# A change to a kernel

A Trainium2 kernel in raw Bass. Each change is traced through the code before it is run; then its result is given, and at the end why.

## The kernel

This version passes the check below. Parts that the changes do not touch are left out, as marked.

~~~python
from contextlib import ExitStack
import concourse.bass as bass
from concourse import mybir
ALU = mybir.AluOpType
ACT = mybir.ActivationFunctionType
AX = mybir.AxisListType
F32 = mybir.dt.float32
F32R = mybir.dt.float32r
P = 128
SEQ = 64
D = 256
C = D // P
BLK = 512
TPB = BLK // P
SPB = BLK // SEQ
CW = 4
PADDED = SEQ + CW - 1
SCALE = 1.0 / 16.0
EPS = 1e-5
GOLDEN_CENTER = 0.36787944117144233
GOLDEN_LOWER = 0.21231792754821915
GOLDEN_UPPER = 0.5
ATANH_TERMS = 9
class Tally:
    def __init__(self, sem, per_block, base=0):
        self.sem, self.per_block, self.base = sem, per_block, base
    def start(self, eng):
        eng.sem_inc(self.sem, self.base)
    def at(self, b, k):
        return b * self.per_block + (k + self.base)
    def before(self, b):
        return self.at(b, 0)
def decoder_kernel(nc, x, ctx_t, w_xy_d, w_qko_d, w_stage1, w_stage2, channel_vecs, w_experts, temperature, out):
    tokens = x.shape[0]
    NB = tokens // BLK
    NT = tokens // P
    E = w_experts.shape[0]
    WE = w_experts.shape[2]
    STEPS = NB
    PAIR = 2 * STEPS
    EARLY = 3
    x_tiles = x.rearrange("(t p) d -> p t d", p=P)
    out_tiles = out.rearrange("(t p) d -> p t d", p=P)
    with ExitStack() as stack:
        def sb(name, shape, dt=F32):
            return stack.enter_context(nc.sbuf_tensor(name, shape, dt))
        def sem(name):
            return stack.enter_context(nc.semaphore(name))
        def tally(name, per_block):
            return Tally(sem(name), per_block)
        def loop_tally(name, per_step):
            return Tally(sem(name), per_step, base=1)
        x_all = sb("x_all", [P, NT, D])
        x3t_hi = sb("x3t_hi", [P, C, tokens], F32R)
# ... lines 55 to 73 left out
        vec = sb("vec", [P, C, 8])
# ... lines 75 to 78 left out
        inv_temp = sb("inv_temp", [P, 1])
# ... lines 80 to 88 left out
        x1t_hi, x1t_lo, x2t_hi, x2t_lo = h_hi[:, 0], h_lo[:, 0], h_hi[:, 1], h_lo[:, 1]
# ... lines 90 to 92 left out
        sig = sb("sig", [P, 2, C, BLK])
# ... lines 94 to 96 left out
        mult = sb("mult", [P, C, BLK])
# ... lines 98 to 111 left out
        inside, dist, zone, golden, fallback, rank = (sb(n, [P, TPB, E]) for n in (
            "inside", "dist", "zone", "golden", "fallback", "rank"))
# ... lines 114 to 118 left out
        banks = [stack.enter_context(nc.psum_tensor(f"bank{n}", [P, BLK], F32)) for n in range(8)]
        pT = banks[0:2]
        pA = banks[2:4]
# ... lines 122 to 155 left out
        gate_done = tally("gate_done", 4)
        gate_taken = tally("gate_taken", 4)
# ... lines 158 to 172 left out
        v_taken = tally("v_taken", 4)
        score_done = tally("score_done", 2)
        max_done = tally("max_done", 4)
        sub_done = tally("sub_done", 4)
        exp_done = tally("exp_done", 2)
        sum_done = tally("sum_done", 2)
        pv_done = tally("pv_done", 2)
        x2_done = tally("x2_done", TPB)
        router_done = tally("router_done", 1)
        route_step = tally("route_step", 26)
        route_act = tally("route_act", 3)
        split3 = tally("x3_split", 2 * C)
        gu_done = loop_tally("gate_up_done", C)
        silu_done = loop_tally("silu_done", C)
        hraw_done = loop_tally("h_done", C)
        hhi_done = loop_tally("h_hi_done", C)
        hlo_done = loop_tally("h_lo_done", C)
        down_done = loop_tally("down_done", 2)
        acc_done = loop_tally("acc_done", TPB)
        whi_done = loop_tally("w_hi_done", 1)
        wlo_done = loop_tally("w_lo_done", 1)
        QKO, EXPERT0 = 0, 1
        R_LOGIT, R_DIST = 1, 3
        SETUP_STEPS = 7 + ATANH_TERMS + 4
        def gu_banks(n, f):
            if isinstance(n, int) and n < EARLY:
                return banks[2], banks[3]
            return banks[2 * f], banks[2 * f + 1]
        def down_bank(half):
            return banks[4 + half]
        block = stack.enter_context(nc.Block())
        @block.sync
        def _(sp_eng):
            sp_eng.dma_start(x_all[:, 0:TPB, :], x_tiles[:, 0:TPB, :]).then_inc(s_x0, 16)
            sp_eng.dma_start(w_raw[:, 0:C * 2 * D], w_xy_d).then_inc(s_wxy_in, 16)
            sp_eng.dma_start(ctxt[:], ctx_t[0]).then_inc(s_ctx, 16)
            sp_eng.dma_start(x_all[:, TPB:, :], x_tiles[:, TPB:, :]).then_inc(s_xrest, 16)
            sp_eng.wait_ge(s_wxy_lo, 1)
            sp_eng.dma_start(w_raw[:], w_qko_d).then_inc(s_landed, 16)
            sp_eng.wait_ge(wlo_done.sem, wlo_done.before(EXPERT0))
            sp_eng.wait_ge(s_wvo, C)
            sp_eng.dma_start(w_raw[:], w_experts[0]).then_inc(s_landed, 16)
            for b in range(1, NB):
                if b > 0:
                    sp_eng.wait_ge(ctx_lo.sem, ctx_lo.before(b))
                if b > 0:
                    sp_eng.wait_ge(score_done.sem, score_done.before(b))
                sp_eng.dma_start(ctxt[:], ctx_t[b]).then_inc(s_ctx, 16)
            with sp_eng.Fori(1, E) as e:
                sp_eng.wait_ge(wlo_done.sem, wlo_done.before(EXPERT0 + e))
                sp_eng.dma_start(w_raw[:], w_experts[bass.ds(e, 1)].rearrange("o p n -> (o p) n"))\
                    .then_inc(s_landed, 16)
            for b in range(NB):
                sp_eng.wait_ge(acc_done.sem, acc_done.at((E - 1) * STEPS + b, TPB))
                sp_eng.dma_start(out_tiles[:, TPB * b:TPB * b + TPB, :],
                                 x_all[:, TPB * b:TPB * b + TPB, :]).then_inc(s_out, 16)
            sp_eng.wait_ge(s_out, 16 * NB)
        @block.gpsimd
        def _(pool):
# ... lines 232 to 238 left out
            def split_landed(landing, n, hi, lo):
                pool.wait_ge(s_landed, landing * 16 + 16)
                pool.sem_inc(pool_passed, 1)
                pool.tensor_copy(hi, w_raw[:, 0:n]).then_inc(whi_done.sem, 1)
                pool.wait_ge(whi_done.sem, whi_done.at(landing, 1))
                pool.tensor_tensor(lo, w_raw[:, 0:n], hi.bitcast(F32), ALU.subtract).then_inc(wlo_done.sem, 1)
            def split_expert(e, parity):
                split_landed(EXPERT0 + e, WE, w_hi[:, parity, :], w_lo[:, parity, :])
            def inverse_deviation(n, b):
                pool.wait_ge(ln_stats[n].sem, ln_stats[n].at(b, TPB + 2))
                pool.tensor_tensor(rstd[:, n, :], var_eps[:, n, :], exponent[:], ALU.pow).then_inc(ln_rstd[n].sem, 1)
            def input_gate(b):
                for c in range(C):
                    pool.wait_ge(conv_step.sem, conv_step.at(b, CW * (c + 1)))
                    pool.wait_ge(gate_taken.sem, gate_taken.at(b, 2 * c + 1))
                    if b > 0:
                        pool.wait_ge(scan_step.sem, scan_step.before(b))
                    pool.tensor_tensor(gated[:, c, :], xc[:, c, :], sig[:, 0, c, :], ALU.mult)\
                        .then_inc(gated_done.sem, 1)
# ... lines 258 to 267 left out
            def split_x3(b):
                cols = slice(BLK * b, BLK * b + BLK)
                for c in range(C):
                    pool.wait_ge(t_hi[2].sem, t_hi[2].at(b, c + 1))
                    pool.tensor_copy(x3t_hi[:, c, cols], x3t[:, c, :]).then_inc(split3.sem, 1)
                for c in range(C):
                    pool.wait_ge(split3.sem, split3.at(b, c + 1))
                    pool.tensor_tensor(x3t_lo[:, c, cols], x3t[:, c, :], x3t_hi[:, c, cols].bitcast(F32),
                                       ALU.subtract).then_inc(split3.sem, 1)
            def split_h(n, parity):
                for f in range(C):
                    pool.wait_ge(hraw_done.sem, hraw_done.at(n, f + 1))
                    pool.wait_ge(hhi_done.sem, hhi_done.at(n, f + 1))
                    pool.tensor_tensor(h_lo[:, parity, f, :], h_raw[parity][:, f, :],
                                       h_hi[:, parity, f, :].bitcast(F32), ALU.subtract).then_inc(hlo_done.sem, 1)
            def next_expert(e, parity):
                pool.wait_ge(down_done.sem, down_done.at((e - 1) * STEPS - 1, 2))
                split_expert(e, parity)
            pool.memset(xr_pad[:], 0.0).then_inc(s_const, 1)
# ... lines 287 to 309 left out
                    pool.wait_ge(k_done.sem, k_done.at(NB - 1, C))
                    pool.wait_ge(v_done.sem, v_done.at(NB - 1, 2))
                    split_expert(1, 1)
                    split_h(0, 0)
                if i >= 1:
                    inverse_deviation(2, i - 1)
            split_h(1, 1)
            split_x3(NB - 1)
            split_h(2, 0)
            with pool.Fori(0, E // 2 - 1) as pair:
                for j in range(EARLY, EARLY + PAIR):
                    split_h(pair * PAIR + j, j % 2)
                    if j % STEPS == 0:
                        next_expert(pair * 2 + 1 + j // STEPS, (j // STEPS + 1) % 2)
            for n in range((E - 2) * STEPS + EARLY, E * STEPS):
                split_h(n, n % 2)
        @block.scalar
        def _(act):
            for t in (silu_done, hhi_done):
                t.start(act)
            act.dma_start(vec[:], channel_vecs).then_inc(s_vec, 16)
            act.dma_start(temp[:], temperature.partition_broadcast(P)).then_inc(s_vec, 16)
            act.dma_start(w1[:], w_stage1).then_inc(s_w1, 16)
            act.dma_start(w2[:], w_stage2).then_inc(s_w2, 16)
# ... lines 334 to 337 left out
            def copy_out(b, psum, dst, ready, k, taken):
                act.wait_ge(ready.sem, ready.at(b, k + 1))
                act.activation(dst, psum, ACT.Copy).then_inc(taken.sem, 1)
            def take_t(n, b, dst):
                for c in range(C):
                    copy_out(b, pT[c][:], dst[:, c, :], t_done[n], c, t_hi[n])
            def take_xr(b):
                act.wait_ge(s_const, 2)
                if b > 0:
                    act.wait_ge(conv_step.sem, conv_step.before(b))
                for c in range(C):
                    copy_out(b, pA[c][:].rearrange("p (s t) -> p s t", s=SPB), xr_pad[:, c, :, CW - 1:PADDED],
                             xr_done, c, xr_taken)
            def gelus(b):
                if b > 0:
                    act.wait_ge(scan_step.sem, scan_step.before(b))
                for c in range(C):
                    act.wait_ge(y_done.sem, y_done.at(b, c + 1))
                    act.activation(gelu_y[:, c, :], pA[c][:], ACT.Gelu).then_inc(y_taken.sem, 1)
            def sigmoids(b):
                if b > 0:
                    act.wait_ge(gated_done.sem, gated_done.before(b))
                for c in range(C):
                    for g in range(2):
                        act.wait_ge(gate_done.sem, gate_done.at(b, 2 * c + g + 1))
                        act.activation(sig[:, g, c, :], pA[g][:], ACT.Sigmoid,
                                       bias=vec[:, c, 5 + g:6 + g]).then_inc(gate_taken.sem, 1)
            def decays(b):
                act.wait_ge(s_setup, SETUP_STEPS)
                if b > 0:
                    act.wait_ge(scan_step.sem, scan_step.before(b))
                act.wait_ge(gate_taken.sem, gate_taken.at(b, 4))
                for c in range(C):
                    act.activation(a[:, c, :], sig[:, 1, c, :], ACT.Exp,
                                   scale=neg_decay[:, c:c + 1]).then_inc(decay_done.sem, 1)
                for c in range(C):
                    act.wait_ge(decay_done.sem, decay_done.at(b, c + 1))
                    act.activation(mult[:, c, :], a[:, c, :], ACT.Square).then_inc(square_done.sem, 1)
            def tanhs(b):
                for c in range(C):
                    act.activation(tnh[:, c, :], sig[:, 1, c, :], ACT.Tanh,
                                   scale=decay[:, c:c + 1]).then_inc(decay_done.sem, 1)
            def roots(b):
                for c in range(C):
                    act.wait_ge(multsq_done.sem, multsq_done.at(b, c + 1))
                    act.activation(mult[:, c, :], tnh[:, c, :], ACT.Sqrt).then_inc(sqrt_done.sem, 1)
            def take_v(b, n):
                copy_out(b, pB[n % 2][:].rearrange("p (t d) -> p t d", t=2),
                         (v_ctx, v_new)[n // 2][:, 2 * (n % 2):2 * (n % 2) + 2, :], v_done, n, v_taken)
            def exponentials(b):
                for s in range(2):
                    act.wait_ge(sub_done.sem, sub_done.at(b, 4))
                    part = probs[SEQ * s:SEQ * s + SEQ, :, :, s, :]
                    act.activation(part, part, ACT.Exp, scale=SCALE).then_inc(exp_done.sem, 1)
            def take_tp(b):
                if b >= 2:
                    act.wait_ge(route_step.sem, route_step.before(b - 1))
                for n in range(2):
                    copy_out(b, pT[n][:].rearrange("p (t k q) -> p t k q", t=2, k=2),
                             probs_t[:, 2 * n:2 * n + 2, :, :], tp_done, n, tp_taken)
            def route_sigmoid(b):
                act.wait_ge(route_step.sem, route_step.at(b, R_LOGIT))
                act.activation(inside[:], inside[:], ACT.Sigmoid).then_inc(route_act.sem, 1)
            def route_exponentials(b):
                act.wait_ge(route_step.sem, route_step.at(b, R_DIST))
                act.activation(golden[:], dist[:], ACT.Exp, scale=-10.0).then_inc(route_act.sem, 1)
                act.activation(fallback[:], dist[:], ACT.Exp, scale=-1.0 / 0.3).then_inc(route_act.sem, 1)
            def silu(n, f, parity):
                act.wait_ge(gu_done.sem, gu_done.at(n, f + 1))
                act.activation(silu_g[:, parity, f, :], gu_banks(n, f)[0][:], ACT.Silu).then_inc(silu_done.sem, 1)
            def round_h(n, parity):
                for f in range(C):
                    act.wait_ge(hraw_done.sem, hraw_done.at(n, f + 1))
                    act.activation(h_hi[:, parity, f, :], h_raw[parity][:, f, :], ACT.Copy).then_inc(hhi_done.sem, 1)
            take_t(0, 0, x1t_hi)
            take_xr(0)
            for i in range(NB + 1):
                if i < NB:
                    sigmoids(i)
                if i == 0:
                    for k in range(C):
                        act.wait_ge(s_wvo, k + 1)
                        act.activation(w_vo_hi[:, k, :], pS[k][:, 0:D], ACT.Copy).then_inc(s_wvo_hi, 1)
                if i >= 1:
                    take_t(1, i - 1, x2t_hi)
                if i < NB:
                    decays(i)
                    tanhs(i)
                else:
                    silu(0, 0, 0)
                if i == 0:
                    take_t(0, 1, x1t_hi)
                if i >= 2:
                    if i > 2:
                        act.wait_ge(split3.sem, split3.before(i - 2))
                    take_t(2, i - 2, x3t)
                if i < NB:
# ... lines 435 to 465 left out
            silu(1, 1, 1)
            round_h(1, 1)
            act.wait_ge(split3.sem, split3.before(NB - 1))
            take_t(2, NB - 1, x3t)
            silu(2, 0, 0)
            silu(2, 1, 0)
            round_h(2, 0)
            route_sigmoid(NB - 1)
            route_exponentials(NB - 1)
            with act.Fori(0, E // 2 - 1) as pair:
                for j in range(EARLY, EARLY + PAIR):
                    for f in range(C):
                        silu(pair * PAIR + j, f, j % 2)
                    round_h(pair * PAIR + j, j % 2)
            for n in range((E - 2) * STEPS + EARLY, E * STEPS):
                for f in range(C):
                    silu(n, f, n % 2)
                round_h(n, n % 2)
        @block.tensor
        def _(pe):
            for t in (gu_done, down_done):
                t.start(pe)
            def product(dst, lhs, rhs, done=None):
                for k in range(C):
                    last = pe.matmul(dst, lhs(k), rhs(k), start=(k == 0), stop=(k == C - 1))
                if done is not None:
                    last.then_inc(done.sem, 1)
            def split_product(dst, lhs_hi, lhs_lo, rhs_hi, rhs_lo, done=None):
                n = 0
                for k in range(C):
                    for p, q in ((lhs_hi, rhs_hi), (lhs_hi, rhs_lo), (lhs_lo, rhs_hi)):
                        last = pe.matmul(dst, p(k), q(k), start=(n == 0), stop=(n == 3 * C - 1))
                        n += 1
                if done is not None:
                    last.then_inc(done.sem, 1)
            def transposes(n, b):
                for c in range(C):
                    for t in range(TPB):
                        if c == 0:
                            pe.wait_ge(ln_done[n].sem, ln_done[n].at(b, t + 1))
                        last = pe.transpose(pT[c][:, P * t:P * t + P], xn[n][:, t, P * c:P * c + P], ident[:])
                    last.then_inc(t_done[n].sem, 1)
# ... lines 508 to 515 left out
            def y(b):
                for n in range(C):
                    pe.wait_ge(gate_taken.sem, gate_taken.at(b, C + n + 1))
                    cols = slice(D + P * n, D + P * n + P)
                    split_product(pA[n][:], lambda k: w_xy_hi[:, k, cols], lambda k: w_xy_lo[:, k, cols],
                                  lambda k: x1t_hi[:, k, :], lambda k: x1t_lo[:, k, :], y_done)
            def gates(b, c):
                pe.wait_ge(conv_step.sem, conv_step.at(b, CW * (c + 1)))
                for g in range(2):
                    if c > 0:
                        pe.wait_ge(gate_taken.sem, gate_taken.at(b, g + 1))
                    elif b > 0:
                        pe.wait_ge(x1_done.sem, x1_done.at(b - 1, g + 1))
                    else:
                        pe.wait_ge(xr_taken.sem, xr_taken.at(b, g + 1))
                    pe.matmul(pA[g][:], w_gates[:, g, c, :], xc[:, c, :], start=True, stop=True)\
                        .then_inc(gate_done.sem, 1)
            def resid(b):
                pe.wait_ge(scan_step.sem, scan_step.at(b, 4 * C))
# ... lines 535 to 542 left out
            def queries(b):
                pe.wait_ge(t_lo[1].sem, t_lo[1].at(b, C))
                if b > 0:
                    pe.wait_ge(v_taken.sem, v_taken.before(b))
                for n in range(C):
                    cols = slice(P * n, P * n + P)
                    split_product(pB[n][:], lambda k: w_q_hi[:, k, cols], lambda k: w_q_lo[:, k, cols],
                                  lambda k: x2t_hi[:, k, :], lambda k: x2t_lo[:, k, :], q_done)
            def keys(b):
                if b > 0:
                    pe.wait_ge(x2_done.sem, x2_done.before(b))
                    pe.wait_ge(route_step.sem, route_step.at(b - 1, R_LOGIT))
                for n in range(C):
                    cols = slice(P * n, P * n + P)
                    split_product(pS[n][:], lambda k: w_k_hi[:, k, cols], lambda k: w_k_lo[:, k, cols],
                                  lambda k: x2t_hi[:, k, :], lambda k: x2t_lo[:, k, :], k_done)
            def values(b, n):
                if n < 2:
                    pe.wait_ge(ctx_lo.sem, ctx_lo.at(b, C))
                    pe.wait_ge(q_taken.sem, q_taken.at(b, n + 1))
                    hi, lo, w, wl = ctxt_hi, ctxt_lo, w_o_hi, w_o_lo
# ... lines 564 to 592 left out
            def attend(b):
                pe.wait_ge(sub_done.sem, sub_done.at(b, 4))
                pe.wait_ge(v_taken.sem, v_taken.at(b, 4))
                for t in range(TPB):
                    pe.wait_ge(tp_taken.sem, tp_taken.at(b, t // 2 + 1))
                    dst = pS[t // 2][:, D * (t % 2):D * (t % 2) + D]
                    for m, v in enumerate((v_ctx, v_new)):
                        last = pe.matmul(dst, probs_t[:, t, m, :], v[:, t, :], start=(m == 0), stop=(m == 1))
                    if t % 2:
                        last.then_inc(pv_done.sem, 1)
            def router(b):
                pe.wait_ge(t_hi[2].sem, t_hi[2].at(b, C))
                pe.wait_ge(x2_done.sem, x2_done.at(b, TPB))
                for t in range(TPB):
                    product(pS[0][:, E * t:E * t + E], lambda k: x3t[:, k, P * t:P * t + P], lambda k: w_r[:, k, :],
                            router_done if t == TPB - 1 else None)
            def gate_up(n, j, f):
                par, cols = (j // STEPS) % 2, slice(BLK * (j % STEPS), BLK * (j % STEPS) + BLK)
                for which in range(2):
                    def at(k):
                        start = (which * C + k) * D + P * f
                        return slice(start, start + P)
                    split_product(gu_banks(n, f)[which][:], lambda k: w_hi[:, par, at(k)], lambda k: w_lo[:, par, at(k)],
                                  lambda k: x3t_hi[:, k, cols], lambda k: x3t_lo[:, k, cols],
                                  gu_done if which else None)
            def gate_ups(n, j):
                for f in range(C):
                    pe.wait_ge(hraw_done.sem, hraw_done.at(n - 1, f + 1))
                    gate_up(n, j, f)
            def down(n, j):
                par = (j // STEPS) % 2
                pe.wait_ge(acc_done.sem, acc_done.before(n))
                pe.wait_ge(hlo_done.sem, hlo_done.at(n, C))
                for t in range(TPB):
                    def rows(f):
                        start = (2 * C + f) * D
                        return slice(start, start + D)
                    tile = slice(P * t, P * t + P)
                    split_product(down_bank(t // 2)[:, D * (t % 2):D * (t % 2) + D],
                                  lambda f: h_hi[:, j % 2, f, tile], lambda f: h_lo[:, j % 2, f, tile],
                                  lambda f: w_hi[:, par, rows(f)], lambda f: w_lo[:, par, rows(f)],
                                  down_done if t % 2 else None)
# ... lines 635 to 648 left out
            for i in range(NB + 1):
# ... lines 650 to 676 left out
                else:
                    pe.wait_ge(hraw_done.sem, hraw_done.at(0, 1))
                    gate_up(0, 0, 1)
                if i >= 1:
                    values(i - 1, 2)
                    probs_transpose(i - 1)
                    values(i - 1, 3)
                if i < NB - 1:
                    gates(i + 1, 0)
                elif i == NB - 1:
                    pe.wait_ge(wlo_done.sem, wlo_done.at(EXPERT0, 1))
                    pe.wait_ge(x1_done.sem, x1_done.at(NB - 1, 2))
                    gate_up(0, 0, 0)
                if i >= 1:
                    attend(i - 1)
            for n in range(1, EARLY):
                pe.wait_ge(hraw_done.sem, hraw_done.at(n - 1, C))
                gate_up(n, n, 0)
                down(n - 1, n - 1)
                pe.wait_ge(hraw_done.sem, hraw_done.at(n, 1))
                gate_up(n, n, 1)
                if n == 1:
                    transposes(2, NB - 1)
                    router(NB - 1)
            pe.wait_ge(split3.sem, split3.at(NB - 1, 2 * C))
            with pe.Fori(0, E // 2 - 1) as pair:
                for j in range(EARLY, EARLY + PAIR):
                    if j % STEPS == 0:
                        pe.wait_ge(wlo_done.sem, wlo_done.at(pair * 2 + (EXPERT0 + j // STEPS), 1))
                    gate_ups(pair * PAIR + j, j)
                    down(pair * PAIR + (j - 1), j - 1)
            for n in range((E - 2) * STEPS + EARLY, E * STEPS + 1):
                if n < E * STEPS:
                    if n % STEPS == 0:
                        pe.wait_ge(wlo_done.sem, wlo_done.at(EXPERT0 + n // STEPS, 1))
                    gate_ups(n, n)
                down(n - 1, n - 1)
        @block.vector
        def _(dve):
            for t in (hraw_done, acc_done):
                t.start(dve)
            def layernorm(n, b):
                if b > 0:
                    dve.wait_ge(t_done[n].sem, t_done[n].before(b))
                if n:
                    dve.wait_ge((x1_done, x2_done)[n - 1].sem, (x1_done, x2_done)[n - 1].at(b, (2, TPB)[n - 1]))
                for t in range(TPB):
                    dve.bn_stats(stats[:, n, t, :], x_all[:, TPB * b + t, :]).then_inc(ln_stats[n].sem, 1)
                for t in range(TPB):
                    dve.wait_ge(ln_stats[n].sem, ln_stats[n].at(b, t + 1))
                    ins = dve.bn_aggr(mv[:, n, t, :], stats[:, n, t, :])
                ins.then_inc(ln_stats[n].sem, 1)
                dve.wait_ge(ln_stats[n].sem, ln_stats[n].at(b, TPB + 1))
                dve.tensor_scalar(var_eps[:, n, :], mv[:, n, :, 1], EPS, None, ALU.add).then_inc(ln_stats[n].sem, 1)
            def normalize(n, b):
                dve.wait_ge(ln_rstd[n].sem, ln_rstd[n].at(b, 1))
                for t in range(TPB):
                    dve.tensor_scalar(xn[n][:, t, :], x_all[:, TPB * b + t, :], mv[:, n, t, 0:1], rstd[:, n, t:t + 1],
                                      ALU.subtract, ALU.mult).then_inc(ln_done[n].sem, 1)
            def rest_of_t(n, b, hi, lo):
                for c in range(C):
                    dve.wait_ge(t_hi[n].sem, t_hi[n].at(b, c + 1))
                    dve.tensor_tensor(lo[:, c, :], pT[c][:], hi[:, c, :].bitcast(F32), ALU.subtract)\
                        .then_inc(t_lo[n].sem, 1)
            def conv(b):
                if b > 0:
                    dve.wait_ge(gate_done.sem, gate_done.before(b))
                if b > 0:
                    dve.wait_ge(gated_done.sem, gated_done.before(b))
                for c in range(C):
                    dve.wait_ge(xr_taken.sem, xr_taken.at(b, c + 1))
                    view = xc[:, c, :].rearrange("p (s t) -> p s t", s=SPB)
                    for i in range(CW):
                        src = xr_pad[:, c, :, i:i + SEQ]
                        if i == 0:
                            ins = dve.tensor_scalar(view, src, vec[:, c, 0:1], vec[:, c, 4:5], ALU.mult, ALU.add)
                        else:
                            dve.wait_ge(conv_step.sem, conv_step.at(b, CW * c + i))
                            ins = dve.scalar_tensor_tensor(out=view, in0=src, scalar=vec[:, c, i:i + 1], in1=view,
                                                           op0=ALU.mult, op1=ALU.add)
                        ins.then_inc(conv_step.sem, 1)
            def multiplier_squared(b):
                for c in range(C):
# ... lines 760 to 763 left out
            def scan(b):
                if b > 0:
                    dve.wait_ge(resid_done.sem, resid_done.before(b))
                for c in range(C):
                    dve.wait_ge(square_done.sem, square_done.at(b, c + 1))
                    dve.memset(a[:, c, :].rearrange("p (s t) -> p s t", s=SPB)[:, :, 0:1], 0.0)\
                        .then_inc(scan_step.sem, 1)
                    dve.wait_ge(sqrt_done.sem, sqrt_done.at(b, c + 1))
                    dve.wait_ge(gated_done.sem, gated_done.at(b, c + 1))
                    dve.tensor_tensor(h[:, c, :], gated[:, c, :], mult[:, c, :], ALU.mult).then_inc(scan_step.sem, 1)
                    dve.wait_ge(scan_step.sem, scan_step.at(b, 4 * c + 2))
                    dve.tensor_tensor_scan(h[:, c, :], a[:, c, :], h[:, c, :], 0.0, ALU.mult, ALU.add)\
                        .then_inc(scan_step.sem, 1)
                    dve.wait_ge(scan_step.sem, scan_step.at(b, 4 * c + 3))
                    dve.wait_ge(y_taken.sem, y_taken.at(b, c + 1))
                    dve.tensor_tensor(h[:, c, :], h[:, c, :], gelu_y[:, c, :], ALU.mult).then_inc(scan_step.sem, 1)
# ... lines 780 to 785 left out
            def softmax_shift(b):
                def own(n, s):
                    return pS[n][SEQ * s:SEQ * s + SEQ, :].rearrange("p (t m s k) -> p t m s k", t=2, m=2, s=2)[:, :, :, s, :]
                for n in range(2):
                    dve.wait_ge(score_done.sem, score_done.at(b, n + 1))
                    for s in range(2):
                        dve.tensor_reduce(smax[SEQ * s:SEQ * s + SEQ, 2 * n:2 * n + 2], own(n, s), AX.XY, ALU.max)\
                            .then_inc(max_done.sem, 1)
                for n in range(2):
                    for s in range(2):
                        dve.wait_ge(max_done.sem, max_done.at(b, 2 * n + s + 1))
                        rows = slice(SEQ * s, SEQ * s + SEQ)
                        for u in range(2):
                            t = 2 * n + u
                            ins = dve.tensor_scalar(probs[rows, t, :, s, :], own(n, s)[:, u, :, :],
                                                    smax[rows, t:t + 1], None, ALU.subtract)
                        ins.then_inc(sub_done.sem, 1)
            def softmax_sum(b):
                dve.wait_ge(exp_done.sem, exp_done.at(b, 2))
# ... lines 805 to 808 left out
            def x2(b):
                dve.wait_ge(sum_done.sem, sum_done.at(b, 2))
                for t in range(TPB):
                    if t % 2 == 0:
                        dve.wait_ge(pv_done.sem, pv_done.at(b, t // 2 + 1))
                    tile = x_all[:, TPB * b + t, :]
                    dve.scalar_tensor_tensor(out=tile, in0=pS[t // 2][:, D * (t % 2):D * (t % 2) + D],
                                             scalar=sinv[:, t:t + 1], in1=tile, op0=ALU.mult, op1=ALU.add)\
                        .then_inc(x2_done.sem, 1)
            def route_logits(b):
                dve.wait_ge(router_done.sem, router_done.at(b, 1))
                dve.tensor_scalar(inside[:], pS[0][:, 0:TPB * E].rearrange("p (t e) -> p t e", t=TPB),
                                  inv_temp[:, 0:1], None, ALU.mult).then_inc(route_step.sem, 1)
            def route_distance(b):
                dve.wait_ge(route_act.sem, route_act.at(b, 1))
                dve.tensor_scalar(zone[:], inside[:], GOLDEN_CENTER, None, ALU.subtract).then_inc(route_step.sem, 1)
                dve.wait_ge(route_step.sem, route_step.at(b, 2))
                dve.scalar_tensor_tensor(out=dist[:], in0=zone[:], scalar=-1.0, in1=zone[:], op0=ALU.mult,
                                         op1=ALU.max).then_inc(route_step.sem, 1)
            def route_weights(b):
                done = [R_DIST]
                def step(ins):
                    done[0] += 1
                    ins.then_inc(route_step.sem, 1)
                    dve.wait_ge(route_step.sem, route_step.at(b, done[0]))
                def spread(v):
                    return v[:].unsqueeze(2).to_broadcast([P, TPB, E])
                dve.wait_ge(route_step.sem, route_step.at(b, R_DIST))
                step(dve.tensor_scalar(zone[:], inside[:], GOLDEN_UPPER, None, ALU.is_le))
                step(dve.scalar_tensor_tensor(out=zone[:], in0=inside[:], scalar=GOLDEN_LOWER, in1=zone[:],
                                              op0=ALU.is_ge, op1=ALU.mult))
                dve.wait_ge(route_act.sem, route_act.at(b, 3))
                step(dve.tensor_tensor(golden[:], golden[:], zone[:], ALU.mult))
                step(dve.tensor_reduce(gsum[:], golden[:], AX.X, ALU.add))
                step(dve.tensor_scalar(none_in[:], gsum[:], 1e-8, None, ALU.is_lt))
                fb_i = fallback[:].unsqueeze(3).to_broadcast([P, TPB, E, E])
                fb_j = fallback[:].unsqueeze(2).to_broadcast([P, TPB, E, E])
                step(dve.tensor_tensor(above, fb_j, fb_i, ALU.is_gt))
                step(dve.tensor_tensor(equal, fb_j, fb_i, ALU.is_equal))
                dve.wait_ge(s_const, 5)
                step(dve.tensor_tensor(equal, equal, earlier[:].unsqueeze(1).to_broadcast([P, TPB, E, E]), ALU.mult))
                step(dve.tensor_tensor(above, above, equal, ALU.add))
                step(dve.tensor_reduce(rank[:], above, AX.X, ALU.add))
                step(dve.scalar_tensor_tensor(out=fallback[:], in0=rank[:], scalar=2.0, in1=fallback[:],
                                              op0=ALU.is_lt, op1=ALU.mult))
                step(dve.tensor_reduce(fsum[:], fallback[:], AX.X, ALU.add))
                step(dve.tensor_scalar(fsum[:], fsum[:], 1e-8, None, ALU.max))
                step(dve.reciprocal(fsum[:], fsum[:]))
                step(dve.tensor_tensor(fsum[:], fsum[:], none_in[:], ALU.mult))
                step(dve.tensor_tensor(fallback[:], fallback[:], spread(fsum), ALU.mult))
                step(dve.tensor_scalar(none_in[:], none_in[:], -1.0, 1.0, ALU.mult, ALU.add))
                step(dve.tensor_tensor(golden[:], golden[:], spread(none_in), ALU.mult))
                step(dve.tensor_tensor(golden[:], golden[:], fallback[:], ALU.add))
                step(dve.tensor_reduce(gsum[:], golden[:], AX.X, ALU.add))
                step(dve.tensor_scalar(gsum[:], gsum[:], 1e-8, None, ALU.max))
                step(dve.reciprocal(gsum[:], gsum[:]))
                step(dve.tensor_tensor(combine[:, TPB * b:TPB * b + TPB, :], golden[:], spread(gsum), ALU.mult))
                assert done[0] == route_step.per_block
            def gated_up(n, f, parity):
                dve.wait_ge(silu_done.sem, silu_done.at(n, f + 1))
                dve.wait_ge(gu_done.sem, gu_done.at(n, f + 1))
                dve.tensor_tensor(h_raw[parity][:, f, :], gu_banks(n, f)[1][:], silu_g[:, parity, f, :], ALU.mult)\
                    .then_inc(hraw_done.sem, 1)
            def gated_ups(n, parity):
                dve.wait_ge(hlo_done.sem, hlo_done.before(n - 1))
                for f in range(C):
                    gated_up(n, f, parity)
            def accumulate(n, e, blk):
                dve.wait_ge(acc_done.sem, acc_done.before(n))
                for t in range(TPB):
                    if t % 2 == 0:
                        dve.wait_ge(down_done.sem, down_done.at(n, t // 2 + 1))
                    at = TPB * blk + t
                    weight = combine[:, at, e:e + 1] if isinstance(e, int) else combine[:, at, bass.ds(e, 1)]
                    dve.scalar_tensor_tensor(out=x_all[:, at, :], in0=down_bank(t // 2)[:, D * (t % 2):D * (t % 2) + D],
                                             scalar=weight, in1=x_all[:, at, :], op0=ALU.mult, op1=ALU.add)\
                        .then_inc(acc_done.sem, 1)
            dve.wait_ge(s_x0, 16)
            layernorm(0, 0)
            steps = [0]
            def setup(ins):
                steps[0] += 1
                ins.then_inc(s_setup, 1)
                dve.wait_ge(s_setup, steps[0])
            dve.wait_ge(s_vec, 32)
# ... lines 894 to 910 left out
            setup(dve.scalar_tensor_tensor(out=sp[:, 2, :], in0=sp[:, 2, :], scalar=1.0, in1=sp[:, 3, :],
                                           op0=ALU.add, op1=ALU.mult))
            setup(dve.tensor_scalar(sp[:, 4, :], vec[:, :, 7], 0.0, 8.0, ALU.max, ALU.mult))
            setup(dve.scalar_tensor_tensor(out=decay[:], in0=sp[:, 2, :], scalar=16.0, in1=sp[:, 4, :],
                                           op0=ALU.mult, op1=ALU.add))
            setup(dve.tensor_scalar(neg_decay[:], decay[:], -1.0, None, ALU.mult))
            assert steps[0] == SETUP_STEPS
            conv(0)
            for i in range(NB + 1):
                if i >= 1:
                    rest_of_t(1, i - 1, x2t_hi, x2t_lo)
                if i < NB - 1:
                    if i == 0:
                        dve.wait_ge(s_xrest, 16)
                    layernorm(0, i + 1)
                if i == 0:
                    for k in range(C):
                        dve.wait_ge(s_wvo_hi, k + 1)
                        dve.tensor_tensor(w_vo_lo[:, k, :], pS[k][:, 0:D], w_vo_hi[:, k, :].bitcast(F32),
                                          ALU.subtract).then_inc(s_wvo_lo, 1)
                if i == 0:
                    normalize(0, i + 1)
                    rest_of_t(0, i + 1, x1t_hi, x1t_lo)
                if i < NB:
                    multiplier_squared(i)
                if 0 < i < NB - 1:
                    normalize(0, i + 1)
                if i == NB:
                    gated_up(0, 0, 0)
                if i >= 3:
                    route_weights(i - 3)
                if i >= 2:
                    route_logits(i - 2)
                if i == NB:
                    route_distance(NB - 2)
                    route_weights(NB - 2)
                if i < NB:
                    scan(i)
                if 0 < i < NB - 1:
                    rest_of_t(0, i + 1, x1t_hi, x1t_lo)
                if i >= 1:
                    softmax_shift(i - 1)
                if 2 <= i < NB:
                    route_distance(i - 2)
                if i < NB - 1:
                    conv(i + 1)
                if i < NB:
                    x1(i)
                    layernorm(1, i)
                else:
                    gated_up(0, 1, 0)
                if i >= 1:
                    softmax_sum(i - 1)
                if i < NB:
                    normalize(1, i)
                if i >= 1:
                    x2(i - 1)
                    layernorm(2, i - 1)
                    normalize(2, i - 1)
            gated_up(1, 0, 1)
            accumulate(0, 0, 0)
            gated_up(1, 1, 1)
            route_logits(NB - 1)
            gated_ups(2, 0)
            accumulate(1, 0, 1)
            route_distance(NB - 1)
            route_weights(NB - 1)
            with dve.Fori(0, E // 2 - 1) as pair:
                for j in range(EARLY, EARLY + PAIR):
                    gated_ups(pair * PAIR + j, j % 2)
                    accumulate(pair * PAIR + (j - 1), pair * 2 + (j - 1) // STEPS, (j - 1) % STEPS)
            for n in range((E - 2) * STEPS + EARLY, E * STEPS + 1):
                if n < E * STEPS:
                    gated_ups(n, n % 2)
                accumulate(n - 1, (n - 1) // STEPS, (n - 1) % STEPS)
def lay_rows(w):
    return w.reshape(2, 128, -1).transpose(1, 0, 2)
def kernel(**inputs):
    import numpy as np
    import concourse.bacc as bacc
    from concourse.bass_utils import run_bass_kernel_spmd
    v = {n: np.asarray(a) for n, a in inputs.items()}
    B, S, d = v["x"].shape
    tokens = B * S
    def block_diagonal(w):
        out = np.zeros((2, 8, 16, 8, 16), w.dtype)
        for n in range(8):
            out[:, n, :, n, :] = w.reshape(2, 8, 16, 16)[:, n]
        return out.reshape(2, 128, 128).transpose(1, 0, 2)
    def flat(*parts):
        return np.ascontiguousarray(np.concatenate([p.reshape(128, -1) for p in parts], axis=1))
    def channels(a):
        return a.reshape(2, 128).T.reshape(128, 2, 1)
# ... lines 1004 to 1025 left out
    args = [nc.dram_tensor(n, a.shape, mybir.dt.from_np(a.dtype), kind="ExternalInput").ap() for n, a in arrays.items()]
    out = nc.dram_tensor("out", (tokens, d), F32, kind="ExternalOutput").ap()
# ... lines 1028 to 1031 left out
~~~

## The check

Each version is built for the chip and then run in the instruction-level simulator with its race detector on. The run must end, and the outputs must be finite and agree with the reference within bounds. A version can fail by a data race, a semaphore race, a deadlock, NaN or inf, wrong values, a read of memory that it has not written, or a refusal by the build. The simulator fills memory that was never written with NaN and refuses most reads of bytes that still belong to an earlier tile.

## Change 1, to the kernel above

~~~diff
--- before.py
+++ after.py
@@ -38,7 +38,8 @@
     WE = w_experts.shape[2]
     STEPS = NB
     PAIR = 2 * STEPS
-    EARLY = 3
+    EARLY = 2
+    LOOPED = 4
     x_tiles = x.rearrange("(t p) d -> p t d", p=P)
     out_tiles = out.rearrange("(t p) d -> p t d", p=P)
     with ExitStack() as stack:
@@ -179,7 +180,8 @@
         pv_done = tally("pv_done", 2)
         x2_done = tally("x2_done", TPB)
         router_done = tally("router_done", 1)
-        route_step = tally("route_step", 26)
+        logits_done = tally("logits_done", 1)
+        route_step = tally("route_step", 25)
         route_act = tally("route_act", 3)
         split3 = tally("x3_split", 2 * C)
         gu_done = loop_tally("gate_up_done", C)
@@ -192,7 +194,7 @@
         whi_done = loop_tally("w_hi_done", 1)
         wlo_done = loop_tally("w_lo_done", 1)
         QKO, EXPERT0 = 0, 1
-        R_LOGIT, R_DIST = 1, 3
+        R_DIST, R_RANKED = 2, 13
         SETUP_STEPS = 7 + ATANH_TERMS + 4
         def gu_banks(n, f):
             if isinstance(n, int) and n < EARLY:
@@ -316,12 +318,13 @@
             split_h(1, 1)
             split_x3(NB - 1)
             split_h(2, 0)
+            split_h(3, 1)
             with pool.Fori(0, E // 2 - 1) as pair:
-                for j in range(EARLY, EARLY + PAIR):
+                for j in range(LOOPED, LOOPED + PAIR):
                     split_h(pair * PAIR + j, j % 2)
                     if j % STEPS == 0:
                         next_expert(pair * 2 + 1 + j // STEPS, (j // STEPS + 1) % 2)
-            for n in range((E - 2) * STEPS + EARLY, E * STEPS):
+            for n in range((E - 2) * STEPS + LOOPED, E * STEPS):
                 split_h(n, n % 2)
         @block.scalar
         def _(act):
@@ -354,14 +357,13 @@
                 for c in range(C):
                     act.wait_ge(y_done.sem, y_done.at(b, c + 1))
                     act.activation(gelu_y[:, c, :], pA[c][:], ACT.Gelu).then_inc(y_taken.sem, 1)
-            def sigmoids(b):
+            def sigmoids(b, c):
                 if b > 0:
                     act.wait_ge(gated_done.sem, gated_done.before(b))
-                for c in range(C):
-                    for g in range(2):
-                        act.wait_ge(gate_done.sem, gate_done.at(b, 2 * c + g + 1))
-                        act.activation(sig[:, g, c, :], pA[g][:], ACT.Sigmoid,
-                                       bias=vec[:, c, 5 + g:6 + g]).then_inc(gate_taken.sem, 1)
+                for g in range(2):
+                    act.wait_ge(gate_done.sem, gate_done.at(b, 2 * c + g + 1))
+                    act.activation(sig[:, g, c, :], pA[g][:], ACT.Sigmoid,
+                                   bias=vec[:, c, 5 + g:6 + g]).then_inc(gate_taken.sem, 1)
             def decays(b):
                 act.wait_ge(s_setup, SETUP_STEPS)
                 if b > 0:
@@ -396,7 +398,7 @@
                     copy_out(b, pT[n][:].rearrange("p (t k q) -> p t k q", t=2, k=2),
                              probs_t[:, 2 * n:2 * n + 2, :, :], tp_done, n, tp_taken)
             def route_sigmoid(b):
-                act.wait_ge(route_step.sem, route_step.at(b, R_LOGIT))
+                act.wait_ge(logits_done.sem, logits_done.at(b, 1))
                 act.activation(inside[:], inside[:], ACT.Sigmoid).then_inc(route_act.sem, 1)
             def route_exponentials(b):
                 act.wait_ge(route_step.sem, route_step.at(b, R_DIST))
@@ -413,13 +415,15 @@
             take_xr(0)
             for i in range(NB + 1):
                 if i < NB:
-                    sigmoids(i)
+                    sigmoids(i, 0)
+                if i >= 1:
+                    take_t(1, i - 1, x2t_hi)
+                if i < NB:
+                    sigmoids(i, 1)
                 if i == 0:
                     for k in range(C):
                         act.wait_ge(s_wvo, k + 1)
                         act.activation(w_vo_hi[:, k, :], pS[k][:, 0:D], ACT.Copy).then_inc(s_wvo_hi, 1)
-                if i >= 1:
-                    take_t(1, i - 1, x2t_hi)
                 if i < NB:
                     decays(i)
                     tanhs(i)
@@ -472,12 +476,15 @@
             round_h(2, 0)
             route_sigmoid(NB - 1)
             route_exponentials(NB - 1)
+            silu(3, 0, 1)
+            silu(3, 1, 1)
+            round_h(3, 1)
             with act.Fori(0, E // 2 - 1) as pair:
-                for j in range(EARLY, EARLY + PAIR):
+                for j in range(LOOPED, LOOPED + PAIR):
                     for f in range(C):
                         silu(pair * PAIR + j, f, j % 2)
                     round_h(pair * PAIR + j, j % 2)
-            for n in range((E - 2) * STEPS + EARLY, E * STEPS):
+            for n in range((E - 2) * STEPS + LOOPED, E * STEPS):
                 for f in range(C):
                     silu(n, f, n % 2)
                 round_h(n, n % 2)
@@ -551,7 +558,7 @@
             def keys(b):
                 if b > 0:
                     pe.wait_ge(x2_done.sem, x2_done.before(b))
-                    pe.wait_ge(route_step.sem, route_step.at(b - 1, R_LOGIT))
+                    pe.wait_ge(logits_done.sem, logits_done.before(b))
                 for n in range(C):
                     cols = slice(P * n, P * n + P)
                     split_product(pS[n][:], lambda k: w_k_hi[:, k, cols], lambda k: w_k_lo[:, k, cols],
@@ -689,23 +696,25 @@
                     gate_up(0, 0, 0)
                 if i >= 1:
                     attend(i - 1)
-            for n in range(1, EARLY):
-                pe.wait_ge(hraw_done.sem, hraw_done.at(n - 1, C))
-                gate_up(n, n, 0)
-                down(n - 1, n - 1)
-                pe.wait_ge(hraw_done.sem, hraw_done.at(n, 1))
-                gate_up(n, n, 1)
-                if n == 1:
-                    transposes(2, NB - 1)
-                    router(NB - 1)
+            pe.wait_ge(hraw_done.sem, hraw_done.at(0, C))
+            gate_up(1, 1, 0)
+            down(0, 0)
+            pe.wait_ge(hraw_done.sem, hraw_done.at(1, 1))
+            gate_up(1, 1, 1)
+            transposes(2, NB - 1)
+            router(NB - 1)
+            gate_ups(2, 2)
+            down(1, 1)
             pe.wait_ge(split3.sem, split3.at(NB - 1, 2 * C))
+            gate_ups(3, 3)
+            down(2, 2)
             with pe.Fori(0, E // 2 - 1) as pair:
-                for j in range(EARLY, EARLY + PAIR):
+                for j in range(LOOPED, LOOPED + PAIR):
                     if j % STEPS == 0:
                         pe.wait_ge(wlo_done.sem, wlo_done.at(pair * 2 + (EXPERT0 + j // STEPS), 1))
                     gate_ups(pair * PAIR + j, j)
                     down(pair * PAIR + (j - 1), j - 1)
-            for n in range((E - 2) * STEPS + EARLY, E * STEPS + 1):
+            for n in range((E - 2) * STEPS + LOOPED, E * STEPS + 1):
                 if n < E * STEPS:
                     if n % STEPS == 0:
                         pe.wait_ge(wlo_done.sem, wlo_done.at(EXPERT0 + n // STEPS, 1))
@@ -818,31 +827,33 @@
             def route_logits(b):
                 dve.wait_ge(router_done.sem, router_done.at(b, 1))
                 dve.tensor_scalar(inside[:], pS[0][:, 0:TPB * E].rearrange("p (t e) -> p t e", t=TPB),
-                                  inv_temp[:, 0:1], None, ALU.mult).then_inc(route_step.sem, 1)
+                                  inv_temp[:, 0:1], None, ALU.mult).then_inc(logits_done.sem, 1)
             def route_distance(b):
                 dve.wait_ge(route_act.sem, route_act.at(b, 1))
                 dve.tensor_scalar(zone[:], inside[:], GOLDEN_CENTER, None, ALU.subtract).then_inc(route_step.sem, 1)
-                dve.wait_ge(route_step.sem, route_step.at(b, 2))
+                dve.wait_ge(route_step.sem, route_step.at(b, 1))
                 dve.scalar_tensor_tensor(out=dist[:], in0=zone[:], scalar=-1.0, in1=zone[:], op0=ALU.mult,
                                          op1=ALU.max).then_inc(route_step.sem, 1)
-            def route_weights(b):
-                done = [R_DIST]
+                dve.wait_ge(route_step.sem, route_step.at(b, R_DIST))
+                dve.tensor_scalar(zone[:], inside[:], GOLDEN_UPPER, None, ALU.is_le).then_inc(route_step.sem, 1)
+                dve.wait_ge(route_step.sem, route_step.at(b, R_DIST + 1))
+                dve.scalar_tensor_tensor(out=zone[:], in0=inside[:], scalar=GOLDEN_LOWER, in1=zone[:],
+                                         op0=ALU.is_ge, op1=ALU.mult).then_inc(route_step.sem, 1)
+            def spread(v):
+                return v[:].unsqueeze(2).to_broadcast([P, TPB, E])
+            def route_ranks(b):
+                done = [R_DIST + 2]
                 def step(ins):
                     done[0] += 1
                     ins.then_inc(route_step.sem, 1)
                     dve.wait_ge(route_step.sem, route_step.at(b, done[0]))
-                def spread(v):
-                    return v[:].unsqueeze(2).to_broadcast([P, TPB, E])
-                dve.wait_ge(route_step.sem, route_step.at(b, R_DIST))
-                step(dve.tensor_scalar(zone[:], inside[:], GOLDEN_UPPER, None, ALU.is_le))
-                step(dve.scalar_tensor_tensor(out=zone[:], in0=inside[:], scalar=GOLDEN_LOWER, in1=zone[:],
-                                              op0=ALU.is_ge, op1=ALU.mult))
+                fb_i = fallback[:].unsqueeze(3).to_broadcast([P, TPB, E, E])
+                fb_j = fallback[:].unsqueeze(2).to_broadcast([P, TPB, E, E])
                 dve.wait_ge(route_act.sem, route_act.at(b, 3))
+                dve.wait_ge(route_step.sem, route_step.at(b, R_DIST + 2))
                 step(dve.tensor_tensor(golden[:], golden[:], zone[:], ALU.mult))
                 step(dve.tensor_reduce(gsum[:], golden[:], AX.X, ALU.add))
                 step(dve.tensor_scalar(none_in[:], gsum[:], 1e-8, None, ALU.is_lt))
-                fb_i = fallback[:].unsqueeze(3).to_broadcast([P, TPB, E, E])
-                fb_j = fallback[:].unsqueeze(2).to_broadcast([P, TPB, E, E])
                 step(dve.tensor_tensor(above, fb_j, fb_i, ALU.is_gt))
                 step(dve.tensor_tensor(equal, fb_j, fb_i, ALU.is_equal))
                 dve.wait_ge(s_const, 5)
@@ -851,6 +862,13 @@
                 step(dve.tensor_reduce(rank[:], above, AX.X, ALU.add))
                 step(dve.scalar_tensor_tensor(out=fallback[:], in0=rank[:], scalar=2.0, in1=fallback[:],
                                               op0=ALU.is_lt, op1=ALU.mult))
+                assert done[0] == R_RANKED
+            def route_weights(b):
+                done = [R_RANKED]
+                def step(ins):
+                    done[0] += 1
+                    ins.then_inc(route_step.sem, 1)
+                    dve.wait_ge(route_step.sem, route_step.at(b, done[0]))
                 step(dve.tensor_reduce(fsum[:], fallback[:], AX.X, ALU.add))
                 step(dve.tensor_scalar(fsum[:], fsum[:], 1e-8, None, ALU.max))
                 step(dve.reciprocal(fsum[:], fsum[:]))
@@ -917,8 +935,6 @@
             assert steps[0] == SETUP_STEPS
             conv(0)
             for i in range(NB + 1):
-                if i >= 1:
-                    rest_of_t(1, i - 1, x2t_hi, x2t_lo)
                 if i < NB - 1:
                     if i == 0:
                         dve.wait_ge(s_xrest, 16)
@@ -937,17 +953,21 @@
                     normalize(0, i + 1)
                 if i == NB:
                     gated_up(0, 0, 0)
-                if i >= 3:
-                    route_weights(i - 3)
                 if i >= 2:
                     route_logits(i - 2)
                 if i == NB:
+                    route_ranks(NB - 3)
+                    route_weights(NB - 3)
                     route_distance(NB - 2)
+                    route_ranks(NB - 2)
                     route_weights(NB - 2)
                 if i < NB:
                     scan(i)
                 if 0 < i < NB - 1:
                     rest_of_t(0, i + 1, x1t_hi, x1t_lo)
+                if 3 <= i < NB:
+                    route_ranks(i - 3)
+                    route_weights(i - 3)
                 if i >= 1:
                     softmax_shift(i - 1)
                 if 2 <= i < NB:
@@ -966,6 +986,9 @@
                 if i >= 1:
                     x2(i - 1)
                     layernorm(2, i - 1)
+                if i < NB:
+                    rest_of_t(1, i, x2t_hi, x2t_lo)
+                if i >= 1:
                     normalize(2, i - 1)
             gated_up(1, 0, 1)
             accumulate(0, 0, 0)
@@ -974,12 +997,15 @@
             gated_ups(2, 0)
             accumulate(1, 0, 1)
             route_distance(NB - 1)
+            route_ranks(NB - 1)
+            gated_ups(3, 1)
+            accumulate(2, 0, 2)
             route_weights(NB - 1)
             with dve.Fori(0, E // 2 - 1) as pair:
-                for j in range(EARLY, EARLY + PAIR):
+                for j in range(LOOPED, LOOPED + PAIR):
                     gated_ups(pair * PAIR + j, j % 2)
                     accumulate(pair * PAIR + (j - 1), pair * 2 + (j - 1) // STEPS, (j - 1) % STEPS)
-            for n in range((E - 2) * STEPS + EARLY, E * STEPS + 1):
+            for n in range((E - 2) * STEPS + LOOPED, E * STEPS + 1):
                 if n < E * STEPS:
                     gated_ups(n, n % 2)
                 accumulate(n - 1, (n - 1) // STEPS, (n - 1) % STEPS)
~~~

### Trace

1. Hunks in diff order.
- `EARLY` 3→2 and new `LOOPED = 4`: alters `gu_banks` and the Fori ranges.
- New semaphore `logits_done`; `route_step` 26→25 per block; `R_DIST, R_RANKED = 2, 13`.
- Pool peels `split_h(3, 1)`.
- ACT: `sigmoids(b, c)` split with `take_t(1, i-1)` between the halves; `route_sigmoid` waits on `logits_done`; step 3 peeled.
- PE: `keys` waits on `logits_done`; the early steps are written out.
- DVE: the zone tests move into `route_distance`; `route_weights` is cut into ranks and weights, moved after `scan`; `rest_of_t(1, i)` moves to the end of trip i; step 3 is peeled.

2. Value of NB. The passing code waits `split3.at(NB - 1, 2 * C)` just before j=3, and peeled steps 0..2 use blocks 0..2. This fits NB=STEPS=4 and PAIR=8, used below; `NB` itself comes from input shapes not printed.

3. Do the loop bounds still cover every step? Peeled: 0..3. First trip: j=4..11, so n=4..11. Last trip has pair=E/2-2, so n ends at 4E-16+11=4E-5. The tail begins at (E-2)*4+4=4E-4. There is no gap on any of the four engines. `accumulate` covers n-1: step 2 is peeled, step 3 comes at j=4, and the tail reaches 4E-1.

4. Expert weights in the loop. PE at j=4 waits `wlo_done.at(pair * 2 + (EXPERT0 + 1), 1)`, expert 1 on trip 0; j=8 gives expert 2. Pool at j=4 runs `next_expert(2, 0)`, waiting on down of n=3; PE issues `down(3)` in j=4 after `gate_ups(4)`. Pool has already run `split_h(3, 1)`, so `hlo_done.at(3, C)` is met. Last-trip j=8 loads E-4+3=E-1. The counts agree.

5. New banks for n=2: `gu_banks(2, 0)` is now banks 0,1, that is `pT`. Could the last transposes still be unread there? PE runs `transposes(2, NB - 1)`, then `router`, whose first line is `pe.wait_ge(t_hi[2].sem, t_hi[2].at(b, C))`. That counts both ACT copies out of `pT`, and x3 has no DVE remainder read. Bank 0,1 reuse is closed by that line.

6. f=1 of n=2 takes banks 2,3, where n=1 lived. `gate_ups(2, 2)` waits `hraw_done.at(1, 2)`; that DVE product waits `silu_done.at(1, 2)`, so both readers are finished. n=3 f=0 reuses 0,1 after `hraw_done.at(2, 1)`; f=1 after `hraw_done.at(2, 2)`. Inside the Fori n is not an int, so the same alternate banks are used.

7. x3 operands. `gate_ups(2, 2)` reads block 2 before the `split3.at(NB - 1, 2 * C)` wait. Is block 2 split? ACT waits `split3.before(NB - 1)` before `take_t(2, NB - 1, x3t)`, and router waits for that copy. `gate_ups(3, 3)` follows the explicit wait. Ordered.

8. Parity buffers for step 3. `round_h(3, 1)` overwrites `h_hi[:, 1]`, last read by `down(1, 1)`. It waits `hraw_done.at(3, f+1)`; DVE runs `gated_ups(3, 1)` after `accumulate(1, 0, 1)`, which waits both `down_done` counts of n=1. `h_raw[1]` is guarded by `hlo_done.before(2)`. `silu(3)` overwrites `silu_g` parity 1 after `gu_done(3)`, which follows `hraw_done` of n=2, hence n=1's reads. Sound.

9. Cycle check in the tail. DVE: logits(3), gated_ups(2), accumulate(1), distance(3), ranks(3), gated_ups(3), accumulate(2), weights(3). PE: router, gate_ups(2), down(1), gate_ups(3), down(2). ACT: silu(2), round_h(2), sigmoid, exponentials, silu(3). Ranks need `route_act.at(3, 3)`; ACT gets there after `round_h(2)`, which needs only `gated_ups(2)`. down(2) needs accumulate(1) and Pool's `split_h(2, 0)`. Every wait points backward. Accumulate(2) reads `combine` block 2, written at i=NB; accumulate(3) follows `route_weights(3)`.

10. Counts of `route_step`. Distance makes 4. Ranks start at `R_DIST + 2`=4 and take 9 steps: 13, matching the assert. Weights take 12: 25, matching `per_block`. `route_exponentials` waits 25b+2, which needs block b-1 complete, then dist. `take_tp(b)` waits 25(b-1), blocks through b-2 complete. No constant is stale.

11. `inside` is now overwritten by `route_logits(i-2)` before `route_ranks(i-3)`. Does ranks still read it? Its ops read `golden`, `zone`, `gsum`, `fallback`, `above`, `equal`, `earlier`, `rank`; both `inside` comparisons now sit in `route_distance(i-3)`, earlier on DVE. The Trainium skill gives VectorE a strict FIFO and a start only after the pipeline empties; the hazard here is write after read, and the `ln_stats` waits of `layernorm(1, i-1)`, which DVE passes in between, cover those comparisons. `route_sigmoid(i-2)` waits `logits_done`, later still.

12. Do golden, dist or zone get lost? For i=3, DVE runs ranks(0), weights(0), then distance(1). Ranks(0) waits `route_act.at(0, 3)`, so ACT has read `dist`. ACT writes golden for block 1 only after step 27, after weights(0). `zone` is read in a waited step before distance rewrites it. At i=4: ranks(1), weights(1), distance(2), ranks(2), weights(2). Same order.

13. `above` and `equal` are views whose storage is left out. If shared with `probs_t`, ranks(i-3) follows `x2(i-2)`, which waited for attend, and precedes `take_tp(i-1)`, which waits for the block's end. Other sharing cannot be seen.

14. `keys(b)` waits `logits_done.before(b)`=b: logits of b-1 finished, the same event as before.

15. `rest_of_t(1, i)` now precedes `normalize(2, i-1)`. Does `t_hi[1]` of block i depend on that normalize? `take_t(1, i)` comes after `sigmoids(i+1, 0)`, needing `gates(i+1, 0)`, which waits on `conv(i+1)` and `x1(i)`, both earlier on DVE. The transposes need `normalize(1, i)`, also earlier. ACT takes `t(2, i-1)` only after `t(1, i)`, so `normalize(2, i-1)` is needed later. Overwriting `x2t_lo` follows `t_done[1]`, behind `values(i-1, 3)` in PE order, and MATMULs complete in program order. At i=NB the moved call is skipped, with NB-1 done in trip NB-1.

16. `take_t(1, i-1)` before `sigmoids(i, 1)`: could PE hold the transposes behind `y(i)`, which waits `gate_taken` 3 and 4? That order would be a cycle; `gates(i, 1)` ahead of them would not, since it waits only on counts 1 and 2. The lines 650-676 that place `transposes(1, ...)` are left out, so this stays open without being guessed.

17. Weighing. No printed line yields a race, lost value or wrong count. The riskiest new access is gate_up(2) into banks 0,1, closed by router's `t_hi[2]` wait. The residual doubt is the unseen PE order of step 16, which would be a deadlock. The forecast is a pass.

Verdict before the run: it passes the check (chance of passing: 80 in 100).

### Result

The version passed the check.

## Why change 1 passed

A near version failed with a data race:

~~~text
RaceCondition: Single-core race (core 0)
READ(x3t_hi) without proper synchronization with prior op WRITE(x3t_hi) which is Pool instruction #71, but this READ is only synchronized with Pool instructions through #70.
Prior Instruction I-250 :  PL TensorCopy wait:S[t3_hi]>=7 out=[dt.float32r@x3t_hi_set+1536:[[4096, 128], [1, 512]]] in=[dt.float32@x3t_set:[[1024, 128], [1, 512]]]  update:S[x3_split]++1
[cut]
~~~

From that version to this one (the hunks that bear on the fault; 3 others are left out):

~~~diff
--- before.py
+++ after.py
@@ -39,5 +39,6 @@
     STEPS = NB
     PAIR = 2 * STEPS
-    EARLY = 4
+    EARLY = 2
+    LOOPED = 4
     x_tiles = x.rearrange("(t p) d -> p t d", p=P)
     out_tiles = out.rearrange("(t p) d -> p t d", p=P)
@@ -696,21 +697,23 @@
                 if i >= 1:
                     attend(i - 1)
-            for n in range(1, EARLY):
-                pe.wait_ge(hraw_done.sem, hraw_done.at(n - 1, C))
-                gate_up(n, n, 0)
-                down(n - 1, n - 1)
-                pe.wait_ge(hraw_done.sem, hraw_done.at(n, 1))
-                gate_up(n, n, 1)
-                if n == 1:
-                    transposes(2, NB - 1)
-                    router(NB - 1)
+            pe.wait_ge(hraw_done.sem, hraw_done.at(0, C))
+            gate_up(1, 1, 0)
+            down(0, 0)
+            pe.wait_ge(hraw_done.sem, hraw_done.at(1, 1))
+            gate_up(1, 1, 1)
+            transposes(2, NB - 1)
+            router(NB - 1)
+            gate_ups(2, 2)
+            down(1, 1)
             pe.wait_ge(split3.sem, split3.at(NB - 1, 2 * C))
+            gate_ups(3, 3)
+            down(2, 2)
             with pe.Fori(0, E // 2 - 1) as pair:
-                for j in range(EARLY, EARLY + PAIR):
+                for j in range(LOOPED, LOOPED + PAIR):
                     if j % STEPS == 0:
                         pe.wait_ge(wlo_done.sem, wlo_done.at(pair * 2 + (EXPERT0 + j // STEPS), 1))
                     gate_ups(pair * PAIR + j, j)
                     down(pair * PAIR + (j - 1), j - 1)
-            for n in range((E - 2) * STEPS + EARLY, E * STEPS + 1):
+            for n in range((E - 2) * STEPS + LOOPED, E * STEPS + 1):
                 if n < E * STEPS:
                     if n % STEPS == 0:
~~~

Step 3 is peeled out of the loop, and its gate/up products read columns 1536 to 2047 of `x3t_hi` and `x3t_lo`, which Pool fills in `split_x3(NB - 1)`. The line that keeps this right is `pe.wait_ge(split3.sem, split3.at(NB - 1, 2 * C))`, which stands directly before `gate_ups(3, 3)`.

The near version has `EARLY = 4` and `for n in range(1, EARLY):` on the tensor engine. Its trip n=3 therefore runs `gate_up(n, n, 0)` before that same wait, which still stood after the loop. The message's write is Pool #71, at `x3t_hi_set+1536`. Since 1536 is 3 × 512, this is block 3, c=0, and `S[t3_hi]>=7` matches `t_hi[2].at(3, 1)`. The printed text does not name the reading instruction; likely it is the first matmul of `gate_up(3, 3, 0)`. `down(1, 1)` had waited for `split_h(1, 1)`, which Pool issues just before `split_x3(NB - 1)`; that fits "only synchronized with Pool instructions through #70".

In the kernel before the change, step 3 was the loop's first, so the wait preceded it. The deciding rule comes from the message: a read must be synchronized with the write. The overview page likewise says engines synchronize only through semaphores.

The trace in hindsight. The forecast was right. Step 7 decided it: "`gate_ups(3, 3)` follows the explicit wait". Step 17 ranked the reuse of banks 0,1 as riskier.

False words:
- Step 11, "a start only after the pipeline empties": the VectorE page adds that a next op that is not held starts earlier.
- Step 15, "`take_t(1, i)` comes after `sigmoids(i+1, 0)`": not for i=3, because trip 4 skips the sigmoids.
- Step 16, "it waits only on counts 1 and 2": `gates` also waits on `conv_step`, 8 counts into the block for c=1.

Step 2's NB=4 agrees with the message: a row of 4096 over C=2 and 512. Steps 13, 15 and 16 rest partly on left-out lines. The pass settles step 16's doubt about a cycle, and any conflict from step 13's sharing, in the simulator; on a chip, not run.

To carry over. When a loop step is peeled, check that each producer wait which stood before the loop still precedes the peeled step's first read of that data, here `split3` for block 3.
